# A change to a kernel

A Trainium2 kernel in raw Bass. Each change is traced through the code before it is run; then its result is given, and at the end why.

## The inputs

From the reference program:

~~~python
kernel_name = 'mk_decoder_preln_d1_seqx_r4_4fdc66'
~~~

The reference program's inputs, by name, type and shape:

~~~text
x: float32 [16, 256, 256]
ctx_1024: float32 [16, 77, 256]
L0_attn_W: float32 [256, 768]
L0_xattn_Wq: float32 [256, 256]
L0_xattn_bq: float32 [256]
L0_xattn_Wk: float32 [256, 256]
L0_xattn_bk: float32 [256]
L0_xattn_Wv: float32 [256, 256]
L0_xattn_bv: float32 [256]
L0_ffn_Wfc_s: float32 [256, 1024]
L0_ffn_bfc_s: float32 [1024]
L0_ffn_Wproj_s: float32 [1024, 256]
L0_ffn_bproj_s: float32 [256]
L0_ffn_Wr: float32 [256, 8]
L0_ffn_Wfc: float32 [8, 256, 1024]
L0_ffn_bfc: float32 [8, 1024]
L0_ffn_Wproj: float32 [8, 1024, 256]
L0_ffn_bproj: float32 [8, 256]
~~~

## The kernel

This version passes the check below. Parts that the changes do not touch are left out, as marked.

~~~python
from contextlib import ExitStack
import concourse.bass as bass
from concourse import mybir
F32 = mybir.dt.float32
F16 = mybir.dt.float16
I32 = mybir.dt.int32
U32 = mybir.dt.uint32
ALU = mybir.AluOpType
ACT = mybir.ActivationFunctionType
AX = mybir.AxisListType
ds = bass.ds
P = 128
LN_EPS = 1e-5
ATTN_EPS = 1e-6
W_SCALE = 256.0
A_SCALE = 16.0
UNSCALE = 1.0 / (W_SCALE * A_SCALE)
LAG = 4
SLOTS = 4
LAST = 4
CONVERT_FROM = 3
def decoder_layer(nc, x, ctx_in, attn_w, wq_in, bq_in, wk_in, bk_in, wv_in, bv_in,
                  fc_s, bfc_s, proj_s, bproj_s, wr_in, fc, bfc, proj, bproj, out):
    B, S, D = x.shape
    CK = ctx_in.shape[1]
    E, _, H = fc.shape
    T = B * S
    TB = S // P
    TILES = T // P
    DK = D // P
    FC = H // P
    BLK = S
    NSH = T // BLK
    NRT = 2 * T // BLK + E - 1
    NBLK = NSH + NRT
    ROW = D + E + 1
    HALVES = 2 * (E + 1)
    SCALE = float(D) ** -0.5
    CONVERT_END = 8
    LOOPS = (NRT - 4) // SLOTS
    assert CONVERT_FROM + LAST < CONVERT_END < NSH - 2 and CONVERT_END % 2 == 0
    PADS = 3
    PAD_STEPS = NRT // PADS
    assert NRT % 4 == 3 and NRT % PADS == 0 and PAD_STEPS == B - 3
    assert S == 256 and D == 256 and H == 1024 and CK <= P
    rows_dram = nc.dram_tensor("rows_by_expert", [NRT * BLK, ROW], F32).ap()
    x2_dram = nc.dram_tensor("x2_residual", [T, D], F32).ap()
    def tiles_of(ap, b):
        return ap.rearrange("(b t p) n -> b p t n", t=TB, p=P)[ds(b, 1)].rearrange("b p t n -> p (b t) n")
    out_rows = out.rearrange("b s d -> (b s) d")
    x_rows = x.rearrange("b s d -> (b s) d")
    with ExitStack() as stack:
        def sb(name, shape, dt):
            return stack.enter_context(nc.sbuf_tensor(name, shape, dt))
        def pb(name, shape, dt=F32):
            return stack.enter_context(nc.psum_tensor(name, shape, dt))
        def sem(name):
            return stack.enter_context(nc.semaphore(name))
        w1 = sb("w1_parts", [P, HALVES * 2048], F16)
        w2 = sb("w2_parts", [P, HALVES * 2048], F16)
        rows = sb("rows", [P, TILES, ROW], F32)
        rows16 = rows[:, :, :].bitcast(F16)
# ... lines 63 to 86 left out
        max8 = sb("max8", [P, TB, 8], F32)
        max8_at = sb("max8_at", [P, TB, 8], U32)
        top = sb("top_values", [P, TILES, 2], F32)
        top_f = sb("top_experts", [P, TILES, 2], F32)
        dest = sb("dest_rows", [P, 2, TILES], I32)
        blk_expert = sb("block_expert", [P, NRT], I32)
        FW = ROW * TB + 512 + 1024 + 512 + 1024 + 1024 + 256
        fbuf = sb("expert_buffers", [P, FW], F32)
        at = [0]
        def cut(n):
            at[0] += n
            return fbuf[:, at[0] - n:at[0]]
        xrow = cut(ROW * TB).rearrange("p (t w) -> p t w", t=TB)
        x2blk = cut(512).rearrange("p (t n) -> p t n", t=TB)
        xT = [cut(512).bitcast(F16).rearrange("p (k l n) -> p k l n", k=DK, l=2) for _ in range(2)]
        g32 = [cut(256) for _ in range(2)]
        gs = [cut(256).bitcast(F16).rearrange("p (l n) -> p l n", l=2) for _ in range(4)]
        ybuf = [cut(512).rearrange("p (t n) -> p t n", t=TB) for _ in range(2)]
        b2blk = cut(256)
        gate = [sb(f"gate{i}", [P, TB], F32) for i in range(2)]
        token = [sb(f"token{i}", [P, TB], I32) for i in range(SLOTS)]
        last = (HALVES - 6) * 2048
        tail1 = w1[:, last:last + 4 * 2048].bitcast(F32)
        tail2 = w2[:, last:last + 4 * 2048].bitcast(F32)
        regions = [[tail1, 0, 4096], [tail2, 0, 4096], [fbuf, 0, FW]]
        def lend(n, pattern=None, **dims):
            for r in regions:
                if r[2] - r[1] >= n:
                    r[1] += n
                    ap = r[0][:, r[1] - n:r[1]]
                    return ap.rearrange(pattern, **dims) if pattern else ap
            raise ValueError("no room")
        proj16 = lend(DK * 4 * D).bitcast(F16).rearrange("p (k l n) -> p k l n", k=DK, l=2)
        wk = lend(DK * D, "p (k n) -> p k n", k=DK)
        wv = lend(DK * D, "p (k n) -> p k n", k=DK)
# ... lines 122 to 143 left out
        def scratch(n):
            route[0][1] += n
            return tail2[:, route[0][1] - n:route[0][1]]
        TE = TILES * E
        def te(ap):
            return ap.rearrange("p (t e) -> p t e", e=E)
# ... lines 150 to 193 left out
        hid = [bank0, bank3]
        ypair = [bank_kv, bank_st]
        rowT_ps = bank7[:, :].bitcast(F16)
        s = {}
        for name in ("proj_loaded proj_hi proj_lo const_loaded x_loaded ctx_loaded w1_loaded w2_loaded x2_stored pads_stored "
# ... lines 199 to 202 left out
                     "state_done state_copied attn_done z_step x1_ready "
                     "ctxT_done ctxT_copied k2v2_done k2_ready v2_ready q2_done q2_ready "
                     "scores_done smax_step smax_ready p_ready rinv_ready pT_done pT_copied pv_done x2_ready "
                     "logits_done logits_copied max_step top_step top_ready hi_step xf_ready w1_hi w2_hi w1_lo w2_lo "
                     "route_step route_iota exp_gate counts_done picked_ready routed rows_sent "
                     "up_done gelu_done g_hi g_ready down_done y_read y_ready rowT_done xT_ready "
                     "meta_taken carried xrow_loaded x2blk_loaded b2_loaded y_stored0 y_stored1 y_added").split():
            s[name] = sem(name)
        block = stack.enter_context(nc.Block())
        def live(b):
            return not isinstance(b, int) or 0 <= b < B
        def got(eng, name, b):
            eng.wait_ge(s[name], b + 1)
        def got_if(eng, name, b):
            if isinstance(b, int):
                b = min(b, B - 1)
                if b < 0:
                    return
            eng.wait_ge(s[name], b + 1)
        def apart(eng):
            eng.wait_ge(s["ones_set"], 1)
        def steps(eng, step, first, end):
            for i in range(-2, first):
                step(i)
            with eng.Fori(first, end) as i:
                step(i)
            for i in range(end, B + LAG + 1):
                step(i)
        def half_of(i):
            if isinstance(i, int) and not LAG <= i < B:
                return 2 * E + i if i in (0, 1) else None
            return i - LAG
        def part_count(i):
            if isinstance(i, int) and not LAG <= i < B:
                return min(max(i, 0), 2)
            return i - (LAG - 2)
        def stream(eng, body):
            body(0, 0, False, None)
            for G in range(1, CONVERT_END):
                body(G, G % 2, False, "shared")
            with eng.Fori(CONVERT_END // 2, NSH // 2 - 1) as j:
                for c in range(2):
                    body(2 * j + c, c, False, "shared", prior=j + (c - 1))
            body(NSH - 2, 0, False, "shared")
            body(NSH - 1, 1, False, "shared")
            body(NSH, 0, True, "shared", slot=0)
            for n in range(1, 3):
                body(NSH + n, n % 2, True, "routed", slot=n)
            with eng.Fori(0, LOOPS) as j:
                for c in range(SLOTS):
                    body(SLOTS * j + (NSH + 3 + c), (3 + c) % 2, True, "routed", at_start=c == 0, slot=(3 + c) % SLOTS)
            for n in range(3 + LOOPS * SLOTS, NRT):
                body(NSH + n, n % 2, True, "routed", at_start=n == 3 + LOOPS * SLOTS, slot=n % SLOTS)
        def is_last(G):
            return isinstance(G, int) and G == NBLK - 1
        def next_kind(G, routed):
            if is_last(G):
                return None
            return "routed" if routed or (isinstance(G, int) and G == NSH - 1) else "shared"
        w1_half = fc.rearrange("e (k p) f -> (e k) p f", p=P)
        w2_half = proj.rearrange("e (h c p) n -> (e h) p c n", p=P, c=4)
        @block.sync
        def _(sp):
            def load(dst, src):
                sp.dma_start(dst, src).then_inc(s["const_loaded"], 16)
            sp.dma_start(rows[:, 0:TB, 0:D], tiles_of(x_rows, 0)).then_inc(s["x_loaded"], 16)
            for k in range(DK):
                rows_k = slice(k * P, (k + 1) * P)
# ... lines 271 to 281 left out
            w2_shared = proj_s.rearrange("(h c p) n -> h p c n", p=P, c=4)
            def load_half(half, before):
                shared = isinstance(half, int) and half >= 2 * E
                a = w1_shared[half - 2 * E] if shared else w1_half[ds(half, 1)].rearrange("a p f -> p (a f)")
                c = w2_shared[half - 2 * E] if shared else w2_half[ds(half, 1)].rearrange("a p c n -> p (a c) n")
                sp.wait_ge(s["w1_lo"], before)
                sp.dma_start(stage1[:, :], a).then_inc(s["w1_loaded"], 16)
                sp.wait_ge(s["w2_lo"], before)
                sp.dma_start(stage2[:, :, :], c).then_inc(s["w2_loaded"], 16)
            def step(i):
# ... lines 292 to 302 left out
                if (isinstance(b, int) and 1 <= b < B) or not isinstance(b, int):
                    sp.wait_ge(s["x_loaded"], b * 16)
                    sp.dma_start(rows[:, ds(b * TB, TB), 0:D], tiles_of(x_rows, b)).then_inc(s["x_loaded"], 16)
                if live(i - 1):
                    b = i - 1
# ... lines 308 to 319 left out
            sp.wait_ge(s["pads_stored"], PAD_STEPS * 16)
            def load_b2(G, e):
                sp.wait_ge(s["y_read"], G)
                src = bproj_s.rearrange("(a n) -> a n", a=1) if isinstance(e, int) else bproj[ds(e, 1)]
                sp.dma_start(b2blk, src.broadcast_to([P, D])).then_inc(s["b2_loaded"], 16)
            def finish_shared(G, parity):
                got(sp, "y_ready", G)
                sp.dma_start(tiles_of(out_rows, G), ybuf[parity]).then_inc(s[f"y_stored{parity}"], 16)
            def shared_block(G, parity):
                if isinstance(G, int) and G == 0:
                    sp.wait_ge(s["x2_stored"], B * 16)
                else:
                    sp.wait_ge(s["y_ready"], G)
                sp.dma_start(x2blk, tiles_of(x2_dram, G)).then_inc(s["x2blk_loaded"], 16)
                load_b2(G, E)
                if not (isinstance(G, int) and G == 0):
                    finish_shared(G - 1, 1 - parity)
            for G in range(CONVERT_FROM):
                shared_block(G, G % 2)
            sp.wait_ge(s["routed"], 1)
            for q in range(LAST):
                load_half(2 * E - LAST + q, HALVES - LAST + q)
                shared_block(CONVERT_FROM + q, (CONVERT_FROM + q) % 2)
            with sp.Fori((CONVERT_FROM + LAST - 1) // 2, NSH // 2 - 1) as j:
                for c in range(2):
                    shared_block(2 * j + (1 + c), (1 + c) % 2)
            sp.wait_ge(s["rows_sent"], 2 * TILES * 16)
            def load_rows(n):
                sp.wait_ge(s["meta_taken"], n)
                sp.dma_start(xrow, tiles_of(rows_dram, n)).then_inc(s["xrow_loaded"], 16)
            def expert_of(n):
                return sp.value_load(blk_expert[0:1, ds(n, 1)], min_val=0, max_val=E - 1)
            load_rows(0)
            shared_block(NSH - 1, (NSH - 1) % 2)
            load_rows(1)
            load_b2(NSH, expert_of(0))
            finish_shared(NSH - 1, (NSH - 1) % 2)
            with sp.Fori(1, NRT - 1) as n:
                load_rows(n + 1)
                load_b2(n + NSH, expert_of(n))
            load_b2(NRT - 1 + NSH, expert_of(NRT - 1))
        @block.gpsimd
        def _(pool):
            pool.memset(minus_half[:, :], -0.5)
            pool.memset(pad_row, 0.0).then_inc(s["pow_set"], 1)
            pool.memset(ident[:, :], 0.0).then_inc(s["pow_set"], 1)
            pool.memset(earlier[:, :], 1.0).then_inc(s["pow_set"], 1)
            pool.wait_ge(s["pow_set"], 2)
            pool.affine_select(out=ident[:, :], in_=ident[:, :], compare_op=ALU.not_equal, fill=1.0,
                               base=0, pattern=[[-1, P]], channel_multiplier=1).then_inc(s["ident_set"], 1)
            pool.memset(pad_row.bitcast(I32)[:, ROW - 1:ROW], T).then_inc(s["pow_set"], 1)
            pool.wait_ge(s["pow_set"], 3)
            pool.affine_select(out=earlier[:, :], in_=earlier[:, :], compare_op=ALU.is_gt, fill=0.0,
                               base=0, pattern=[[1, P]], channel_multiplier=-1).then_inc(s["ident_set"], 1)
            pool.wait_ge(s["ident_set"], 1)
            pool.tensor_copy(ident16[:, :], ident[:, :]).then_inc(s["ident16_set"], 1)
            def convert_lo(half, before):
                pool.wait_ge(s["w1_hi"], before + 1)
                pool.tensor_tensor(w1[:, ds(half * 2048 + 1024, 1024)], stage1[:, :], w1[:, ds(half * 2048, 1024)],
                                   ALU.subtract).then_inc(s["w1_lo"], 1)
            def step(i):
                if (half := half_of(i)) is not None:
                    convert_lo(half, part_count(i))
                if not isinstance(i, int) or i < B + LAG - 1:
                    pool.wait_ge(s["var_ready"], i + 3)
                    pool.tensor_tensor(rstd[:, :], var_eps[:, :], minus_half[:, :], ALU.pow)\
                        .then_inc(s["rstd_ready"], 1)
# ... lines 387 to 389 left out
            pool.iota(iota_i, [[0, TILES], [1, E]], base=0, channel_multiplier=0).then_inc(s["route_iota"], 1)
            pool.iota(iota_blk_i, [[1, NRT]], base=0, channel_multiplier=0).then_inc(s["route_iota"], 1)
            pool.memset(keep, 1.0).then_inc(s["route_iota"], 1)
            pool.memset(ones_e, 1.0)
# ... lines 394 to 397 left out
            pool.wait_ge(s["route_iota"], 5)
            pool.wait_ge(s["routed"], 1)
            pool.wait_ge(s["pads_stored"], PAD_STEPS * 16)
            for t in range(TILES):
                for j in range(2):
                    pool.indirect_dma_start(
                        out=rows_dram, out_offset=bass.IndirectOffsetOnAxis(ap=dest[:, j, t:t + 1].bitcast(U32), axis=0),
                        in_=rows[:, t, :], in_offset=None).then_inc(s["rows_sent"], 16)
            last_token = pool.to_reg(T - 1)
            def add_block(n, slot):
                pool.wait_ge(s["y_ready"], n + (NSH + 1))
                pool.wait_ge(s["carried"], n)
                if isinstance(n, int) and n == 0:
                    for parity in range(2):
                        pool.wait_ge(s[f"y_stored{parity}"], NSH // 2 * 16)
                else:
                    pool.wait_ge(s["y_added"], n * (16 * TB))
                pool.tensor_tensor(carrier[:, :], minus_half[:, 0:1], minus_half[:, 0:1], ALU.add)\
                    .then_inc(s["carried"], 1)
                for t in range(TB):
                    pool.indirect_dma_start(
                        out=out_rows, out_offset=bass.IndirectOffsetOnAxis(ap=token[slot][:, t:t + 1].bitcast(U32), axis=0),
                        in_=ybuf[slot % 2][:, t, :], in_offset=None, bounds_check=last_token, oob_is_err=False,
                        compute_op=ALU.add).then_inc(s["y_added"], 16)
            add_block(0, 0)
            with pool.Fori(0, (NRT - 3) // SLOTS) as j:
                for c in range(SLOTS):
                    add_block(SLOTS * j + (1 + c), (1 + c) % SLOTS)
            for n in range(NRT - 2, NRT):
                add_block(n, n % SLOTS)
            pool.wait_ge(s["y_added"], NRT * TB * 16)
        @block.scalar
        def _(act):
            def copy(dst, src, name):
                act.activation(dst, src, ACT.Copy).then_inc(s[name], 1)
            def convert_w1(half, before):
                act.wait_ge(s["w1_loaded"], (before + 1) * 16)
                act.activation(w1[:, ds(half * 2048, 1024)], stage1[:, :], ACT.Copy, scale=W_SCALE)
                act.activation(stage1[:, :], stage1[:, :], ACT.Copy, scale=W_SCALE).then_inc(s["w1_hi"], 1)
            def convert_w2(half, before):
                act.wait_ge(s["w2_loaded"], (before + 1) * 16)
                act.activation(w2[:, ds(half * 2048, 1024)], flat_stage[1], ACT.Copy, scale=W_SCALE)\
                    .then_inc(s["w2_hi"], 1)
            def step(i):
# ... lines 442 to 470 left out
                if live(i - 3):
                    got(act, "pT_done", i - 3)
                    got_if(act, "pv_done", i - 4)
                    copy(probT[0:CK, :], pT_ps[0:CK, :], "pT_copied")
                if live(i - 2):
                    got(act, "t2_done", i - 2)
# ... lines 477 to 479 left out
                    act.activation(qfeatT, qps, ACT.Relu, scale=UNSCALE).then_inc(s["reluq_ready"], 1)
                if live(i - 2):
                    got(act, "ctxT_done", i - 2)
                    copy(ctxT, ctxT_ps, "ctxT_copied")
                if isinstance(i, int) and i == B + LAG - 1:
                    got(act, "rowT_done", 0)
                    copy(xT[0].rearrange("p k l n -> p (k l n)"), rowT_ps, "xT_ready")
                if live(i - 4):
                    got(act, "t3_done", i - 4)
                    copy(xnT[2], tr, "t3_copied")
                if isinstance(i, int) and i == 0:
                    act.wait_ge(s["biasT_done"], 1)
                    copy(bias_cols[:, :], bank6[:, 0:NB1 + 2 * DK], "bias_ready")
                    act.wait_ge(s["bias_ready"], 1)
                if live(i - 2):
# ... lines 495 to 507 left out
            steps(act, step, LAG + 1, B)
            act.wait_ge(s["route_step"], 1)
            act.activation(edlog, dlog, ACT.Exp).then_inc(s["exp_gate"], 1)
            def convert_last(half, w, stage, loaded, done):
                act.wait_ge(s[loaded], (HALVES - 2 * E + half + 1) * 16)
                act.activation(w[:, half * 2048:half * 2048 + 1024], stage, ACT.Copy, scale=W_SCALE).then_inc(s[done], 1)
            def body(G, parity, routed, before, at_start=False, slot=0, prior=None):
                e = E
                if routed:
                    e = act.value_load(blk_expert[0:1, ds(G - NSH, 1)], min_val=0, max_val=E - 1)
                for f in range(FC):
                    got(act, "up_done", FC * G + f)
                    if not (isinstance(G, int) and FC * G + f < 2):
                        act.wait_ge(s["g_ready"], FC * G + (f - 1))
                    bias = bias_cols[:, ds(e * FC + f, 1)]
                    act.activation(g32[f % 2], hid[f % 2][:, 0:BLK], ACT.Gelu_apprx_tanh, bias=bias,
                                   scale=UNSCALE).then_inc(s["gelu_done"], 1)
                    if f == 5 and not is_last(G):
                        got(act, "rowT_done", G + 1)
                        copy(xT[1 - parity].rearrange("p k l n -> p (k l n)"), rowT_ps, "xT_ready")
                    if isinstance(G, int) and 0 <= G - CONVERT_FROM < LAST:
                        half = 2 * E - LAST + G - CONVERT_FROM
                        if f == 1:
                            convert_last(half, w1, stage1[:, :], "w1_loaded", "w1_hi")
                        elif f == 3:
                            convert_last(half, w2, flat_stage[1], "w2_loaded", "w2_hi")
            act.wait_ge(s["logits_done"], B)
            stream(act, body)
        @block.vector
        def _(dve):
            route_count = [0]
            def chain(op, name, count, own=False):
                op.then_inc(s[name], 1)
                if own:
                    apart(dve)
                dve.wait_ge(s[name], count)
            def layer_norm(n, b):
                got_if(dve, f"t{n + 1}_done", b - 1)
                if n == 2:
                    got_if(dve, "xf_ready", b - 1)
                for t in range(TB):
                    r = rows[:, ds(b * TB + t, 1), 0:D].rearrange("p a n -> p (a n)")
                    op = dve.tensor_scalar(xn[n][:, t, :], r, mv[:, n, t, 0:1],
                                           rstd[:, n * TB + t:n * TB + t + 1], ALU.subtract, ALU.mult)
                op.then_inc(s[f"xn{n + 1}_ready"], 1)
            def split_lo(n):
                dve.scalar_tensor_tensor(xnT[n][:, :, 1, :], tr, A_SCALE, xnT[n][:, :, 0, :], ALU.mult, ALU.subtract)\
                    .then_inc(s[f"t{n + 1}_split"], 1)
            def step(i):
# ... lines 557 to 573 left out
                if live(i - 3):
# ... lines 575 to 577 left out
                    chain(dve.reduce_max(nmax[:, :], sc_ps, AX.X, negate=True), "smax_step", b + 1)
                    dve.tensor_scalar(nbias[:, :], nmax[:, :], SCALE, None, ALU.mult).then_inc(s["smax_ready"], 1)
                if live(i - 4):
                    b = i - 4
# ... lines 582 to 661 left out
            def then(op):
                route_count[0] += 1
                chain(op, "route_step", route_count[0])
            def over_e(ap):
                return ap.rearrange("p (t a) -> p t a", a=1).broadcast_to([P, TILES, E])
# ... lines 667 to 674 left out
            dve.tensor_tensor(picked.rearrange("p (t e) -> p t e", e=E), hot[0], hot[1], ALU.add)\
                .then_inc(s["picked_ready"], 1)
            def route(part):
                if part == 0:
                    dve.wait_ge(s["exp_gate"], 1)
# ... lines 680 to 715 left out
                elif part < 16:
# ... lines 717 to 721 left out
                    if part == 15:
                        dve.tensor_copy(dest[:, :, :], dest_f).then_inc(s["routed"], 1)
            def evacuate(G, parity, shared, prior=None):
                dve.wait_ge(s["down_done"], FC * (G + 1))
                dve.wait_ge(s["b2_loaded"], 16 * (G + 1))
                if not (isinstance(G, int) and G == 0):
                    if isinstance(G, int) and G in (NSH, NSH + 1):
                        dve.wait_ge(s[f"y_stored{parity}"], 16 * (NSH // 2))
                    elif shared:
                        if not (isinstance(G, int) and G < 2):
                            dve.wait_ge(s[f"y_stored{parity}"], 16 * prior)
                    else:
                        dve.wait_ge(s["y_added"], (16 * TB) * (G - (NSH + 1)))
                for t in range(TB):
                    op = dve.scalar_tensor_tensor(ybuf[parity][:, t, :], ypair[parity][:, t, 0:D], UNSCALE, b2blk,
# ... lines 737 to 739 left out
                if shared:
                    dve.wait_ge(s["x2blk_loaded"], 16 * (G + 1))
                    dve.tensor_tensor(ybuf[parity], ybuf[parity], x2blk, ALU.add).then_inc(s["y_ready"], 1)
                else:
                    for t in range(TB):
                        op = dve.tensor_scalar(ybuf[parity][:, t, :], ybuf[parity][:, t, :], gate[parity][:, t:t + 1], None, ALU.mult)
                    op.then_inc(s["y_ready"], 1)
            def split_last(half, w, stage, ready, done, chunk):
                dve.wait_ge(s[ready], HALVES - 2 * E + half + 1)
                cols = slice(chunk * 512, chunk * 512 + 512)
                op = dve.scalar_tensor_tensor(w[:, half * 2048 + 1024:half * 2048 + 2048][:, cols], stage[:, cols], W_SCALE,
                                              w[:, half * 2048:half * 2048 + 1024][:, cols], ALU.mult, ALU.subtract)
                if chunk == 1:
                    op.then_inc(s[done], 1)
            def body(G, parity, routed, before, at_start=False, slot=-1, prior=None):
                for f in range(FC):
                    c = FC * G + f
                    got(dve, "gelu_done", c)
                    if not (isinstance(c, int) and c < 4):
                        dve.wait_ge(s["down_done"], c - 3)
                    g = gs[f % 4]
                    chain(dve.tensor_scalar(g[:, 0, :], g32[f % 2], A_SCALE, None, ALU.mult), "g_hi", c + 1)
                    dve.scalar_tensor_tensor(g[:, 1, :], g32[f % 2], A_SCALE, g[:, 0, :], ALU.mult, ALU.subtract)\
                        .then_inc(s["g_ready"], 1)
                    if isinstance(G, int) and G < 2:
                        route(FC * G + f)
                    if f == 2 and not (isinstance(G, int) and G == 0):
                        evacuate(G - 1, 1 - parity, shared=before == "shared", prior=(G - 1) // 2 if isinstance(G, int) else prior)
                    if isinstance(G, int) and 0 <= G - CONVERT_FROM < LAST:
                        half = 2 * E - LAST + G - CONVERT_FROM
                        if f in (4, 5):
                            split_last(half, w1, stage1[:, :], "w1_hi", "w1_lo", f - 4)
                        elif f in (6, 7):
                            split_last(half, w2, flat_stage[1], "w2_hi", "w2_lo", f - 6)
                    if f == 6 and next_kind(G, routed) == "routed":
                        n = G + (1 - NSH)
                        expert = dve.value_load(blk_expert[0:1, ds(n, 1)], min_val=0, max_val=E - 1)
                        got(dve, "rowT_done", G + 1)
                        if not (isinstance(n, int) and n < SLOTS):
                            dve.wait_ge(s["y_added"], (n - (SLOTS - 1)) * (16 * TB))
                        dve.tensor_copy(gate[1 - parity][:, :],
                                        xrow[:, :, ds(expert + D, 1)].rearrange("p t a -> p (t a)"))
                        dve.tensor_copy(token[(slot + 1) % SLOTS][:, :], xrow[:, :, ROW - 1].bitcast(I32))\
                            .then_inc(s["meta_taken"], 1)
            dve.wait_ge(s["xf_ready"], B)
            stream(dve, body)
            evacuate(NBLK - 1, 0, shared=False)
        @block.tensor
        def _(pe):
            def tile(t):
                return slice(t * P, (t + 1) * P)
            def transpose_norm(n):
                for t in range(TB):
                    for k in range(DK):
                        op = pe.transpose(tr[:, k, tile(t)], xn[n][:, t, tile(k)], ident[:, :])
                return op
            PASSES = ((0, 0), (0, 1), (1, 0))
            def project_q(dst, first, x):
                for m in range(DK):
                    for k in range(DK):
                        for a, c in PASSES:
                            op = pe.matmul(dst[:, m, :], proj16[:, k, c, first + m * P:first + (m + 1) * P],
                                           x[:, k, a, :], start=(k, a, c) == (0, 0, 0), stop=(k, a, c) == (DK - 1, 1, 0))
                return op
            def transpose_rows(source):
                for k in range(DK):
                    for part in range(2):
                        for t in range(TB):
                            at = ((k * 2 + part) * TB + t) * P
                            op = pe.transpose(rowT_ps[:, at:at + P], source(t, part, k), ident16[:, :])
                op.then_inc(s["rowT_done"], 1)
            def shared_source(G):
                def source(t, part, k):
                    at = part * D + k * P
                    return rows16[:, ds(G * TB + t, 1), at:at + P].rearrange("p a n -> p (a n)")
                return source
            def step(i):
                if live(i):
# ... lines 818 to 918 left out
                    for t in range(TB):
                        for k in range(DK):
                            op = pe.matmul(lg_ps[:, t, :], xnT[2][:, k, tile(t)], wr[:, k, :], start=k == 0, stop=k == DK - 1)
                    op.then_inc(s["logits_done"], 1)
            pe.wait_ge(s["ident_set"], 1)
            steps(pe, step, LAG + 1, B)
            xrow16 = xrow.bitcast(F16)
            def routed_source(t, part, k):
                at = part * D + k * P
                return xrow16[:, t, at:at + P]
            def up(G, parity, e, f):
                c = FC * G + f
                if not (isinstance(c, int) and c < 2):
                    pe.wait_ge(s["gelu_done"], c - 1)
                x = xT[parity]
                for k in range(DK):
                    w_hi, w_lo = (w1[:, ds(e * 4096 + (k * 2048 + part * 1024 + f * P), P)] for part in range(2))
                    pe.matmul(hid[f % 2][:, 0:BLK], w_hi, x[:, k, 0, :], start=k == 0, stop=False)
                    pe.matmul(hid[f % 2][:, 0:BLK], w_hi, x[:, k, 1, :], start=False, stop=False)
                    op = pe.matmul(hid[f % 2][:, 0:BLK], w_lo, x[:, k, 0, :], start=False, stop=k == DK - 1)
                op.then_inc(s["up_done"], 1)
            def down(G, parity, e, f):
                c = FC * G + f
                got(pe, "g_ready", c)
                if f == 0 and not (isinstance(G, int) and G < 2):
                    pe.wait_ge(s["y_read"], G - 1)
                g = gs[f % 4]
                w_hi, w_lo = (w2[:, ds(e * 4096 + ((f // 4) * 2048 + part * 1024 + (f % 4) * 256), D)] for part in range(2))
                for t in range(TB):
                    y = ypair[parity][:, t, 0:D]
                    pe.matmul(y, g[:, 0, tile(t)], w_hi, start=f == 0, stop=False)
                    pe.matmul(y, g[:, 0, tile(t)], w_lo, start=False, stop=False)
                    op = pe.matmul(y, g[:, 1, tile(t)], w_hi, start=False, stop=f == FC - 1)
                op.then_inc(s["down_done"], 1)
            held = [E]
            def body(G, parity, routed, before, at_start=False, slot=0, prior=None):
                def expert_of(n):
                    return pe.value_load(blk_expert[0:1, ds(n, 1)], min_val=0, max_val=E - 1)
                if isinstance(G, int) and G == NSH:
                    pe.wait_ge(s["routed"], 1)
                    pe.wait_ge(s["w1_lo"], HALVES)
                    pe.wait_ge(s["w2_lo"], HALVES)
                e = expert_of(G - NSH) if routed else E
                if before != "routed":
                    e_before = E
                else:
                    e_before = expert_of(G - (NSH + 1)) if at_start else held[0]
                held[0] = e
                for f in range(FC):
                    if f == 0:
                        got(pe, "xT_ready", G)
                    up(G, parity, e, f)
                    if f >= 2:
                        down(G, parity, e, f - 2)
                    elif before is not None:
                        down(G - 1, 1 - parity, e_before, FC - 2 + f)
                    if f == 1 and isinstance(G, int) and G == 0:
                        pe.wait_ge(s["x2_ready"], B)
                        pe.wait_ge(s["logits_copied"], B)
                        pe.wait_ge(s["xf_ready"], B)
                        pe.wait_ge(s["ident_set"], 2)
                        pe.wait_ge(s["ones_set"], 1)
                        pe.wait_ge(s["picked_ready"], 1)
                        pe.matmul(count_ps[:, 0, :], earlier[:, :], picked, start=True, stop=True)
                        pe.matmul(count_ps[:, 1, :], ones16[:, :], picked, start=True, stop=True)\
                            .then_inc(s["counts_done"], 1)
                    if f == 4 and not is_last(G):
                        if next_kind(G, routed) == "routed":
                            pe.wait_ge(s["xrow_loaded"], 16 * (G + (2 - NSH)))
                            transpose_rows(routed_source)
                        else:
                            transpose_rows(shared_source(G + 1))
                if is_last(G):
                    for f in range(FC - 2, FC):
                        down(G, parity, e, f)
            pe.wait_ge(s["w1_lo"], HALVES - 4)
            pe.wait_ge(s["w2_lo"], HALVES - 4)
            stream(pe, body)
_INS = ['x', 'ctx_1024', 'L0_attn_W', 'L0_xattn_Wq', 'L0_xattn_bq', 'L0_xattn_Wk', 'L0_xattn_bk', 'L0_xattn_Wv',
        'L0_xattn_bv', 'L0_ffn_Wfc_s', 'L0_ffn_bfc_s', 'L0_ffn_Wproj_s', 'L0_ffn_bproj_s', 'L0_ffn_Wr',
        'L0_ffn_Wfc', 'L0_ffn_bfc', 'L0_ffn_Wproj', 'L0_ffn_bproj']
def kernel(**inputs):
    import numpy as np
    import concourse.bacc as bacc
    from concourse.bass_utils import run_bass_kernel_spmd
    nc = bacc.Bacc("TRN2", target_bir_lowering=False, num_devices=1)
    arrays, args = {}, []
    for name in _INS:
        a = np.ascontiguousarray(inputs[name])
        arrays["in_" + name] = a
        args.append(nc.dram_tensor("in_" + name, a.shape, mybir.dt.from_np(a.dtype), kind="ExternalInput").ap())
    out = nc.dram_tensor("out", inputs["x"].shape, F32, kind="ExternalOutput").ap()
# ... lines 1011 to 1014 left out
~~~

## The check

Each version is built for the chip and then run in the instruction-level simulator with its race detector on. The run must end, and the outputs must be finite and agree with the reference within bounds. A version can fail by a data race, a semaphore race, a deadlock, NaN or inf, wrong values, a read of memory that it has not written, or a refusal by the build. The simulator fills memory that was never written with NaN and refuses most reads of bytes that still belong to an earlier tile.

## Change 1, to the kernel above

~~~diff
--- before.py
+++ after.py
@@ -44,6 +44,7 @@
     assert NRT % 4 == 3 and NRT % PADS == 0 and PAD_STEPS == B - 3
     assert S == 256 and D == 256 and H == 1024 and CK <= P
     rows_dram = nc.dram_tensor("rows_by_expert", [NRT * BLK, ROW], F32).ap()
+    rows16_dram = rows_dram.bitcast(F16).rearrange("(n r) w -> n r w", r=BLK)[:, :, 0:2 * D]
     x2_dram = nc.dram_tensor("x2_residual", [T, D], F32).ap()
     def tiles_of(ap, b):
         return ap.rearrange("(b t p) n -> b p t n", t=TB, p=P)[ds(b, 1)].rearrange("b p t n -> p (b t) n")
@@ -90,19 +91,20 @@
         top_f = sb("top_experts", [P, TILES, 2], F32)
         dest = sb("dest_rows", [P, 2, TILES], I32)
         blk_expert = sb("block_expert", [P, NRT], I32)
-        FW = ROW * TB + 512 + 1024 + 512 + 1024 + 1024 + 256
+        MW = ROW - D
+        FW = MW * TB + 512 + 1024 + 512 + 1024 + 1024 + 256
         fbuf = sb("expert_buffers", [P, FW], F32)
         at = [0]
         def cut(n):
             at[0] += n
             return fbuf[:, at[0] - n:at[0]]
-        xrow = cut(ROW * TB).rearrange("p (t w) -> p t w", t=TB)
         x2blk = cut(512).rearrange("p (t n) -> p t n", t=TB)
-        xT = [cut(512).bitcast(F16).rearrange("p (k l n) -> p k l n", k=DK, l=2) for _ in range(2)]
+        xT = [cut(512).bitcast(F16).rearrange("p (l k n) -> p l k n", k=DK, l=2) for _ in range(2)]
         g32 = [cut(256) for _ in range(2)]
         gs = [cut(256).bitcast(F16).rearrange("p (l n) -> p l n", l=2) for _ in range(4)]
         ybuf = [cut(512).rearrange("p (t n) -> p t n", t=TB) for _ in range(2)]
         b2blk = cut(256)
+        meta = cut(MW * TB).rearrange("p (t w) -> p t w", t=TB)
         gate = [sb(f"gate{i}", [P, TB], F32) for i in range(2)]
         token = [sb(f"token{i}", [P, TB], I32) for i in range(SLOTS)]
         last = (HALVES - 6) * 2048
@@ -206,7 +208,7 @@
                      "logits_done logits_copied max_step top_step top_ready hi_step xf_ready w1_hi w2_hi w1_lo w2_lo "
                      "route_step route_iota exp_gate counts_done picked_ready routed rows_sent "
                      "up_done gelu_done g_hi g_ready down_done y_read y_ready rowT_done xT_ready "
-                     "meta_taken carried xrow_loaded x2blk_loaded b2_loaded y_stored0 y_stored1 y_added").split():
+                     "meta_taken carried meta_loaded xT_loaded0 xT_loaded1 x2blk_loaded b2_loaded y_stored0 y_stored1 y_added").split():
             s[name] = sem(name)
         block = stack.enter_context(nc.Block())
         def live(b):
@@ -245,14 +247,16 @@
                     body(2 * j + c, c, False, "shared", prior=j + (c - 1))
             body(NSH - 2, 0, False, "shared")
             body(NSH - 1, 1, False, "shared")
-            body(NSH, 0, True, "shared", slot=0)
+            body(NSH, 0, True, "shared", slot=0, nth=1)
             for n in range(1, 3):
-                body(NSH + n, n % 2, True, "routed", slot=n)
+                body(NSH + n, n % 2, True, "routed", slot=n, nth=n // 2 + 1)
             with eng.Fori(0, LOOPS) as j:
                 for c in range(SLOTS):
-                    body(SLOTS * j + (NSH + 3 + c), (3 + c) % 2, True, "routed", at_start=c == 0, slot=(3 + c) % SLOTS)
+                    body(SLOTS * j + (NSH + 3 + c), (3 + c) % 2, True, "routed", at_start=c == 0, slot=(3 + c) % SLOTS,
+                         nth=j * (SLOTS // 2) + (3 + c) // 2 + 1)
             for n in range(3 + LOOPS * SLOTS, NRT):
-                body(NSH + n, n % 2, True, "routed", at_start=n == 3 + LOOPS * SLOTS, slot=n % SLOTS)
+                body(NSH + n, n % 2, True, "routed", at_start=n == 3 + LOOPS * SLOTS, slot=n % SLOTS,
+                     nth=n // 2 + 1)
         def is_last(G):
             return isinstance(G, int) and G == NBLK - 1
         def next_kind(G, routed):
@@ -346,17 +350,31 @@
             sp.wait_ge(s["rows_sent"], 2 * TILES * 16)
             def load_rows(n):
                 sp.wait_ge(s["meta_taken"], n)
-                sp.dma_start(xrow, tiles_of(rows_dram, n)).then_inc(s["xrow_loaded"], 16)
+                sp.dma_start(meta, tiles_of(rows_dram, n)[:, :, D:ROW]).then_inc(s["meta_loaded"], 16)
+            def load_xT(n, parity):
+                sp.wait_ge(s["up_done"], FC * (n + (NSH - 1)))
+                sp.dma_start_transpose(xT[parity].rearrange("p l k n -> p (l k) n"),
+                                       rows16_dram[ds(n, 1)].rearrange("a r w -> (a r) w")).then_inc(s[f"xT_loaded{parity}"], 16)
             def expert_of(n):
                 return sp.value_load(blk_expert[0:1, ds(n, 1)], min_val=0, max_val=E - 1)
             load_rows(0)
             shared_block(NSH - 1, (NSH - 1) % 2)
+            load_xT(0, 0)
             load_rows(1)
+            load_xT(1, 1)
             load_b2(NSH, expert_of(0))
             finish_shared(NSH - 1, (NSH - 1) % 2)
-            with sp.Fori(1, NRT - 1) as n:
-                load_rows(n + 1)
-                load_b2(n + NSH, expert_of(n))
+            load_rows(2)
+            with sp.Fori(0, NRT // 2 - 1) as j:
+                for c in range(2):
+                    load_xT(2 * j + (2 + c), c)
+                    load_b2(2 * j + (1 + c + NSH), expert_of(2 * j + (1 + c)))
+                    if c == 0:
+                        load_rows(2 * j + 3)
+                    else:
+                        load_rows(2 * j + 4)
+            load_xT(NRT - 1, (NRT - 1) % 2)
+            load_b2(NRT - 2 + NSH, expert_of(NRT - 2))
             load_b2(NRT - 1 + NSH, expert_of(NRT - 1))
         @block.gpsimd
         def _(pool):
@@ -483,7 +501,7 @@
                     copy(ctxT, ctxT_ps, "ctxT_copied")
                 if isinstance(i, int) and i == B + LAG - 1:
                     got(act, "rowT_done", 0)
-                    copy(xT[0].rearrange("p k l n -> p (k l n)"), rowT_ps, "xT_ready")
+                    copy(xT[0].rearrange("p l k n -> p (l k n)"), rowT_ps, "xT_ready")
                 if live(i - 4):
                     got(act, "t3_done", i - 4)
                     copy(xnT[2], tr, "t3_copied")
@@ -511,7 +529,7 @@
             def convert_last(half, w, stage, loaded, done):
                 act.wait_ge(s[loaded], (HALVES - 2 * E + half + 1) * 16)
                 act.activation(w[:, half * 2048:half * 2048 + 1024], stage, ACT.Copy, scale=W_SCALE).then_inc(s[done], 1)
-            def body(G, parity, routed, before, at_start=False, slot=0, prior=None):
+            def body(G, parity, routed, before, at_start=False, slot=0, prior=None, nth=None):
                 e = E
                 if routed:
                     e = act.value_load(blk_expert[0:1, ds(G - NSH, 1)], min_val=0, max_val=E - 1)
@@ -522,9 +540,9 @@
                     bias = bias_cols[:, ds(e * FC + f, 1)]
                     act.activation(g32[f % 2], hid[f % 2][:, 0:BLK], ACT.Gelu_apprx_tanh, bias=bias,
                                    scale=UNSCALE).then_inc(s["gelu_done"], 1)
-                    if f == 5 and not is_last(G):
+                    if f == 5 and next_kind(G, routed) == "shared":
                         got(act, "rowT_done", G + 1)
-                        copy(xT[1 - parity].rearrange("p k l n -> p (k l n)"), rowT_ps, "xT_ready")
+                        copy(xT[1 - parity].rearrange("p l k n -> p (l k n)"), rowT_ps, "xT_ready")
                     if isinstance(G, int) and 0 <= G - CONVERT_FROM < LAST:
                         half = 2 * E - LAST + G - CONVERT_FROM
                         if f == 1:
@@ -751,7 +769,7 @@
                                               w[:, half * 2048:half * 2048 + 1024][:, cols], ALU.mult, ALU.subtract)
                 if chunk == 1:
                     op.then_inc(s[done], 1)
-            def body(G, parity, routed, before, at_start=False, slot=-1, prior=None):
+            def body(G, parity, routed, before, at_start=False, slot=-1, prior=None, nth=None):
                 for f in range(FC):
                     c = FC * G + f
                     got(dve, "gelu_done", c)
@@ -774,12 +792,12 @@
                     if f == 6 and next_kind(G, routed) == "routed":
                         n = G + (1 - NSH)
                         expert = dve.value_load(blk_expert[0:1, ds(n, 1)], min_val=0, max_val=E - 1)
-                        got(dve, "rowT_done", G + 1)
+                        dve.wait_ge(s["meta_loaded"], 16 * (n + 1))
                         if not (isinstance(n, int) and n < SLOTS):
                             dve.wait_ge(s["y_added"], (n - (SLOTS - 1)) * (16 * TB))
                         dve.tensor_copy(gate[1 - parity][:, :],
-                                        xrow[:, :, ds(expert + D, 1)].rearrange("p t a -> p (t a)"))
-                        dve.tensor_copy(token[(slot + 1) % SLOTS][:, :], xrow[:, :, ROW - 1].bitcast(I32))\
+                                        meta[:, :, ds(expert, 1)].rearrange("p t a -> p (t a)"))
+                        dve.tensor_copy(token[(slot + 1) % SLOTS][:, :], meta[:, :, E].bitcast(I32))\
                             .then_inc(s["meta_taken"], 1)
             dve.wait_ge(s["xf_ready"], B)
             stream(dve, body)
@@ -802,10 +820,10 @@
                                            x[:, k, a, :], start=(k, a, c) == (0, 0, 0), stop=(k, a, c) == (DK - 1, 1, 0))
                 return op
             def transpose_rows(source):
-                for k in range(DK):
-                    for part in range(2):
+                for part in range(2):
+                    for k in range(DK):
                         for t in range(TB):
-                            at = ((k * 2 + part) * TB + t) * P
+                            at = ((part * DK + k) * TB + t) * P
                             op = pe.transpose(rowT_ps[:, at:at + P], source(t, part, k), ident16[:, :])
                 op.then_inc(s["rowT_done"], 1)
             def shared_source(G):
@@ -922,10 +940,6 @@
                     op.then_inc(s["logits_done"], 1)
             pe.wait_ge(s["ident_set"], 1)
             steps(pe, step, LAG + 1, B)
-            xrow16 = xrow.bitcast(F16)
-            def routed_source(t, part, k):
-                at = part * D + k * P
-                return xrow16[:, t, at:at + P]
             def up(G, parity, e, f):
                 c = FC * G + f
                 if not (isinstance(c, int) and c < 2):
@@ -933,9 +947,9 @@
                 x = xT[parity]
                 for k in range(DK):
                     w_hi, w_lo = (w1[:, ds(e * 4096 + (k * 2048 + part * 1024 + f * P), P)] for part in range(2))
-                    pe.matmul(hid[f % 2][:, 0:BLK], w_hi, x[:, k, 0, :], start=k == 0, stop=False)
-                    pe.matmul(hid[f % 2][:, 0:BLK], w_hi, x[:, k, 1, :], start=False, stop=False)
-                    op = pe.matmul(hid[f % 2][:, 0:BLK], w_lo, x[:, k, 0, :], start=False, stop=k == DK - 1)
+                    pe.matmul(hid[f % 2][:, 0:BLK], w_hi, x[:, 0, k, :], start=k == 0, stop=False)
+                    pe.matmul(hid[f % 2][:, 0:BLK], w_hi, x[:, 1, k, :], start=False, stop=False)
+                    op = pe.matmul(hid[f % 2][:, 0:BLK], w_lo, x[:, 0, k, :], start=False, stop=k == DK - 1)
                 op.then_inc(s["up_done"], 1)
             def down(G, parity, e, f):
                 c = FC * G + f
@@ -951,7 +965,7 @@
                     op = pe.matmul(y, g[:, 1, tile(t)], w_hi, start=False, stop=f == FC - 1)
                 op.then_inc(s["down_done"], 1)
             held = [E]
-            def body(G, parity, routed, before, at_start=False, slot=0, prior=None):
+            def body(G, parity, routed, before, at_start=False, slot=0, prior=None, nth=None):
                 def expert_of(n):
                     return pe.value_load(blk_expert[0:1, ds(n, 1)], min_val=0, max_val=E - 1)
                 if isinstance(G, int) and G == NSH:
@@ -965,7 +979,9 @@
                     e_before = expert_of(G - (NSH + 1)) if at_start else held[0]
                 held[0] = e
                 for f in range(FC):
-                    if f == 0:
+                    if f == 0 and routed:
+                        pe.wait_ge(s[f"xT_loaded{parity}"], 16 * nth)
+                    elif f == 0:
                         got(pe, "xT_ready", G)
                     up(G, parity, e, f)
                     if f >= 2:
@@ -982,12 +998,8 @@
                         pe.matmul(count_ps[:, 0, :], earlier[:, :], picked, start=True, stop=True)
                         pe.matmul(count_ps[:, 1, :], ones16[:, :], picked, start=True, stop=True)\
                             .then_inc(s["counts_done"], 1)
-                    if f == 4 and not is_last(G):
-                        if next_kind(G, routed) == "routed":
-                            pe.wait_ge(s["xrow_loaded"], 16 * (G + (2 - NSH)))
-                            transpose_rows(routed_source)
-                        else:
-                            transpose_rows(shared_source(G + 1))
+                    if f == 4 and next_kind(G, routed) == "shared":
+                        transpose_rows(shared_source(G + 1))
                 if is_last(G):
                     for f in range(FC - 2, FC):
                         down(G, parity, e, f)
~~~

### Trace

1. Diff in order.
- `rows16_dram`: F16 view of the DRAM rows, [NRT, 256, 512].
- `fbuf`: `xrow` goes, `x2blk` comes first, `xT` becomes (l k n), `meta` [P, 2, E+1] comes last, and FW shrinks by 512 floats.
- Semaphores: `xrow_loaded` is replaced by `meta_loaded`, `xT_loaded0` and `xT_loaded1`.
- `stream` passes `nth`.
- Sync: `load_rows` loads only `meta`; `load_xT` is new; the tail loop is unrolled by two.
- Scalar: routed copies into `xT` go, and the flatten order changes.
- Vector: waits `meta_loaded` and reads `meta`.
- Tensor: transpose order changes, routed transposes go, `up` is reindexed, and `xT_loaded` waits are added.

2. Sizes. NRT = 2B + E - 1 and NRT/3 = B - 3 give B = E + 8 and NRT = 3E + 15. NRT % 4 == 3 needs E to be a multiple of 4. For E = 4, B = NSH = 12 and NRT = 27; for E = 8, they are 16 and 39. NSH is even, so routed block n has parity n % 2. E = 4 is used below.

3. Is the transpose legal and correctly laid out? The source is 256 rows by 512 F16 columns and the destination is [128, 4, 256]. The row count is a multiple of 16, the dtype is 2 bytes, the queue is SP and the target is SBUF. The Trainium skill's page "DMA: Bandwidth & Descriptors" asks for these, plus 32-byte alignment. `xT[0]` now starts at float 512 and `xT[1]` at 1024 of `fbuf`, multiples of 32 bytes within that tensor. Source column l*256 + k*128 + p goes to chunk 2l + k, partition p, which is `x[:, l, k, :]`. Hi sits in columns 0..255 and lo in 256..511, as the removed `at = part * D + k * P` read them. The layout agrees.

4. Shared path layout. `at = ((part * DK + k) * TB + t) * P` writes (l, k, t). The copy flattens `"p l k n -> p (l k n)"`, and `up` reads `x[:, 0, k, :]` for hi and `x[:, 1, k, :]` for lo. All three were changed together, the early copy in `step` included.

5. Can `load_xT(n)` overwrite columns still read? It waits `up_done >= FC * (n + (NSH - 1))`. For n = 0 that is 88, the end of the ups of block 10, the last reader of `xT[0]`. For n = 1 it is 96, block 11, the last reader of `xT[1]`. For n = 2 it is 104, block 12. For n = 26 it is 296, block 36. Each is block NSH + n - 2. The last scalar copy, made in body 10 into `xT[1]`, is ordered through `xT_ready` and block 11's matmuls. No overwrite hazard remains here.

6. Do the reads wait for the right transfer? n = 0 and n = 1 give `nth` = 1 on separate semaphores; n = 2 gives 2 on semaphore 0. The loop gives 2j + (3+c)//2 + 1, so n = 3 gives 2, n = 4 gives 3, n = 6 gives 4. LOOPS = 23//4 = 5 covers n = 3..22; n = 23..26 use n//2+1, and 26 gives 14. Semaphore 0 receives n = 0, 2, ..., 26, which is 14 transfers. Load n + 2 cannot issue before block n's ups, which waited for load n, so one transfer per semaphore is in flight.

7. Could the sync queue stall? After rows 0 and shared block 11 comes xT(0). Rows 1 needs `meta_taken` 1, set in body 11 at f = 6 after `meta_loaded` 16. xT(1) needs 96. `load_b2(12)` needs `y_read` 12, from evacuate(11) in body 12, whose xT(0) is already issued. Rows 2 needs `meta_taken` 2, set in body 12 from rows 1. At j = 0: xT(2) needs 104; b2(13) needs evacuate(12) in body 13, which has xT(1) and b2(12); rows 3 needs body 13 at f = 6, with rows 2 issued. Then xT(3) needs 112; b2(14) needs body 14, which has xT(2); rows 4 follows. A middle trip, j = 5, issues xT(12), b2(23), rows 13, xT(13), b2(24), rows 14 in the same pattern. Fori ends at 27//2 - 1 = 12, so j = 11 issues xT 24 and 25, b2 for n = 23 and 24, rows 25 and 26. The tail issues xT(26), b2 for n = 25, b2 for n = 26. Nothing is missed or doubled, and no wait needs a later item of the queue.

8. `meta`. The load takes columns D..D+E, so the gate is at `expert` and the token at E. Load n waits `meta_taken >= n`, and the vector engine waits `16 * (n + 1)` before both copies, so one load is in flight. The shape [P, 2, E+1] matches the sliced tile. The increment sits on the token copy, behind the gate copy on the same FIFO engine.

9. Which orderings left with the removed waits? Scalar does `value_load(blk_expert...)` at G = NSH before any wait of that body. Previously `rowT_done` for the first routed block tied it to `routed`. Does anything still? In bodies 3..6 `convert_last` waits `w1_loaded` counts whose loads sync issues after `sp.wait_ge(s["routed"], 1)`. Scalar is therefore behind `routed` by body 3. Tensor waits `routed` itself at NSH. Vector writes the table and waits `w1_hi` of those same late halves, so it is behind too. That suspicion is closed by `convert_last`.

10. Counts with fewer increments. `rowT_done` and `xT_ready` now stop at NSH. The `rowT_done` waits are G + 1 up to NSH - 1 only, since `next_kind` is "shared" for G <= NSH - 2. At G = NSH - 1 it is "routed" and nothing waits on either. `rowT_ps` reuse is still guarded by `got(pe, "xT_ready", G)` in the shared bodies.

11. DRAM side. Sync waits `rows_sent` for 2*TILES*16 and `pads_stored` before any transpose, so every row read is complete. All transposes are on the SP stream, so the two-stream corruption that page warns of does not arise.

12. Overlay in `fbuf`. Setup tensors are lent from offset 0. `xT[0]` moved from floats 1034..1545 to 512..1023, and it is written at step B+LAG-1, while setup work may still use lent space. `g32` moved from 2058 to 1536. Also FW fell to 4362, and `lend` can raise "no room". The further lend calls (lines 122 to 143) are left out, so neither overlap nor shortage can be shown. This remains an unseen risk, not a finding.

13. Weighing. The printed lines give no fault in data, counts, order or layout. The riskiest new access is the DMA transpose into `xT[parity]`, closed by `sp.wait_ge(s["up_done"], FC * (n + (NSH - 1)))` on one side and `16 * nth` on the other. The residual danger is the shifted overlay, with a data race or a build refusal as its form, and the builder's acceptance of the dynamic transpose. The forecast is a pass.

Verdict before the run: it passes the check (chance of passing: 73 in 100).

### Result

The version passed the check. It also gave the right result on a Trainium2 chip.

## Why change 1 passed

A near version failed with a semaphore race:

~~~text
SemaphoreRace: PE (I-7263) waits for semaphore $191 xT_loaded >= 16, which can be met by SP (I-313) (incremented it to 16) and also by SP (I-317) (incremented it to 32): on hardware the wait may pass after either.
~~~

From that version to this one (the hunks that bear on the fault; 3 others are left out):

~~~diff
--- before.py
+++ after.py
@@ -209,5 +209,5 @@
                      "route_step route_iota exp_gate counts_done picked_ready routed rows_sent "
                      "up_done gelu_done g_hi g_ready down_done y_read y_ready rowT_done xT_ready "
-                     "meta_taken carried meta_loaded xT_loaded x2blk_loaded b2_loaded y_stored0 y_stored1 y_added").split():
+                     "meta_taken carried meta_loaded xT_loaded0 xT_loaded1 x2blk_loaded b2_loaded y_stored0 y_stored1 y_added").split():
             s[name] = sem(name)
         block = stack.enter_context(nc.Block())
@@ -248,12 +248,14 @@
             body(NSH - 2, 0, False, "shared")
             body(NSH - 1, 1, False, "shared")
-            body(NSH, 0, True, "shared", slot=0)
+            body(NSH, 0, True, "shared", slot=0, nth=1)
             for n in range(1, 3):
-                body(NSH + n, n % 2, True, "routed", slot=n)
+                body(NSH + n, n % 2, True, "routed", slot=n, nth=n // 2 + 1)
             with eng.Fori(0, LOOPS) as j:
                 for c in range(SLOTS):
-                    body(SLOTS * j + (NSH + 3 + c), (3 + c) % 2, True, "routed", at_start=c == 0, slot=(3 + c) % SLOTS)
+                    body(SLOTS * j + (NSH + 3 + c), (3 + c) % 2, True, "routed", at_start=c == 0, slot=(3 + c) % SLOTS,
+                         nth=j * (SLOTS // 2) + (3 + c) // 2 + 1)
             for n in range(3 + LOOPS * SLOTS, NRT):
-                body(NSH + n, n % 2, True, "routed", at_start=n == 3 + LOOPS * SLOTS, slot=n % SLOTS)
+                body(NSH + n, n % 2, True, "routed", at_start=n == 3 + LOOPS * SLOTS, slot=n % SLOTS,
+                     nth=n // 2 + 1)
         def is_last(G):
             return isinstance(G, int) and G == NBLK - 1
@@ -353,5 +355,5 @@
                 sp.wait_ge(s["up_done"], FC * (n + (NSH - 1)))
                 sp.dma_start_transpose(xT[parity].rearrange("p l k n -> p (l k) n"),
-                                       rows16_dram[ds(n, 1)].rearrange("a r w -> (a r) w")).then_inc(s["xT_loaded"], 16)
+                                       rows16_dram[ds(n, 1)].rearrange("a r w -> (a r) w")).then_inc(s[f"xT_loaded{parity}"], 16)
             def expert_of(n):
                 return sp.value_load(blk_expert[0:1, ds(n, 1)], min_val=0, max_val=E - 1)
@@ -979,5 +981,5 @@
                 for f in range(FC):
                     if f == 0 and routed:
-                        pe.wait_ge(s["xT_loaded"], 16 * (G + (1 - NSH)))
+                        pe.wait_ge(s[f"xT_loaded{parity}"], 16 * nth)
                     elif f == 0:
                         got(pe, "xT_ready", G)
~~~

The weakest place is the pair `load_xT(0, 0)` and `load_xT(1, 1)`. With E = 4 (NSH = 12) the first is gated by `up_done` 88 and the second by 96. Neither gate waits for the first transfer to land, because block 11 reads `xT[1]`, filled by the scalar copy. Both transposes can therefore be in flight before block 12 starts.

The near version put both on one `xT_loaded`, and its first routed block waited for 16. The message says that wait can be met by I-313 (to 16) and also by I-317 (to 32). These are likely `load_xT(0, 0)` and `load_xT(1, 1)`.

The deciding rule is in the message, and the Trainium skill's DMA page gives the chip's reason: the SDMA engines finish independently, so increments from two transfers in flight sharing a semaphore can mix and meet a wait for the first one's count before it has landed; the page advises one semaphore per in-flight slot. The near version on the chip: not run.

Here `.then_inc(s[f"xT_loaded{parity}"], 16)` and `pe.wait_ge(s[f"xT_loaded{parity}"], 16 * nth)` separate them. The next load on the same semaphore, n + 2, waits for `FC * (n + (NSH + 1))` in `up_done`, that is, for block NSH + n's ups. Those ups come after the tensor engine's wait for load n. At most one transfer per semaphore is unconsumed.

The trace in hindsight. The forecast was right. Step 6 decided it: it shows separate semaphores and that load n + 2 cannot issue before load n is awaited.

Step 10 is false in "nothing waits on either": body 11 still runs `got(pe, "xT_ready", G)`, a wait for 12, met by the twelfth copy, made in body 10.

Step 12 rested on the left-out `lend` lines. The result settles that the shifted overlay neither races nor runs out of room, and that the builder takes the dynamic transpose. Step 7 relied on `y_read` being incremented in the left-out part of `evacuate`, and step 9 on left-out lines for the table write.

To carry over. When a DMA prefetch replaces an engine's copy into a double buffer, check whether the gate of load n + 1 follows the wait on load n or the landing of load n. If it follows neither, give each buffer its own semaphore and recount the wait per buffer.
